# A change to a kernel

A Trainium2 kernel in raw Bass. Each change is traced through the code before it is run; then its result is given, and at the end why.

## The inputs

From the reference program:

~~~python
kernel_name = 'mk_adaln_ffn_d2_seqx_r8_1f5007'
~~~

The reference program's inputs, by name, type and shape:

~~~text
x: float32 [64, 32, 512]
cond_128: float32 [64, 128]
fside_S_0: float32 [32]
L0_cond_weight: float32 [32, 8, 9]
L0_cond_c_weight: float32 [32, 128]
L0_ffn_weight: float32 [512, 512]
L1_cond_W0: float32 [128, 128]
L1_cond_b0: float32 [128]
L1_cond_W1: float32 [128, 128]
L1_cond_b1: float32 [128]
L1_cond_W2: float32 [128, 8]
L1_cond_b2: float32 [8]
L1_cond_weight: float32 [8, 32, 32, 1]
L1_cond_bias_k: float32 [8, 32]
L1_ffn_kernel: bool [512, 512]
L1_ffn_scale: float32 []
~~~

## The kernel

This version passes the check below.

~~~python
from contextlib import ExitStack
import concourse.bass as bass
from concourse import mybir
P = 128
F32 = mybir.dt.float32
F32R = mybir.dt.float32r
F16 = mybir.dt.float16
U8 = mybir.dt.uint8
ALU = mybir.AluOpType
ACT = mybir.ActivationFunctionType
AX_X = mybir.AxisListType.X
QMAX = 127.0
HALF_BIAS = 1536.0
ROUND = 1.5 * 2.0 ** 23 + 0x6600
TINY = 1.2e-38
def adaln_ffn(nc, x, cond, fside, conv_w, cond_w, ffn0_w, w0, b0, w1, b1, w2, b2, mix_w, mix_b,
              ffn1_w, ffn1_scale, out):
    B, C, L = x.shape
    D = cond.shape[1]
    _, CG, TAPS = conv_w.shape
    G = C // CG
    NK = w2.shape[1]
    NB = P // C
    NT = B // NB
    LC = L // P
    PAD = TAPS // 2
    SH = 2
    MS = (TAPS + 1) // SH
    CH = C // 2
    GH = G // 2
    NR = P // (CH * SH)
    HL = L // SH
    XW = L + 2 * PAD
    OL = P // C
    OH = C // OL
    NQ = B * C // 512
    NX = 2
    NX1 = 6
    NH = 3
    WARM = (11, 2, 2)
    assert D == P and CH * SH == C and NR == 4 and MS * SH == TAPS + 1 and NT == 16 and NQ == 4
    x_rows = x.rearrange("b c l -> (b c) l")
    out_rows = out.rearrange("b c l -> (b c) l")
    with ExitStack() as ctx:
        def sb(name, shape, dt=F32):
            return ctx.enter_context(nc.sbuf_tensor(name, shape, dt))
        def sem(name):
            return ctx.enter_context(nc.semaphore(name))
        ident = sb("ident", [P, P])
        ident_h = sb("ident_h", [P, P], F16)
        ones = sb("ones", [P, P])
        ones_r = sb("ones_r", [2, P], F32R)
        ones_h = sb("ones_h", [P, 512], F16)
        half_col = sb("half_col", [P, 1])
        table_col = sb("table_col", [P, 2])
        group_mask = sb("group_mask", [C, G])
        row_mask = sb("row_mask", [P, 2 * NR])
        low_high = sb("low_high", [P, 2])
        ident_p = sb("ident_p", [P, P], F16)
        conv_raw = sb("conv_raw", [C, CG, TAPS])
        conv_spread = sb("conv_spread", [C, MS, SH, G, CG, SH])
        conv_st = sb("conv_st", [P, MS, CH, SH])
        fside_row = sb("fside_row", [1, C])
        fside_rep = sb("fside_rep", [1, 2, NB, CH, SH])
        bias_col = sb("bias_col", [P, 2, NT])
        cond_raw = sb("cond_raw", [B, D])
        cond_w_raw = sb("cond_w_raw", [C, D])
        cond_T = sb("cond_T", [D, B])
        cond_wT = sb("cond_wT", [D, 2, NB, CH, SH])
        q_raw = sb("q_raw", [P, LC, L])
        q_round = sb("q_round", [P, LC, L])
        q_max = sb("q_max", [P, 3, LC])
        q_inv = sb("q_inv", [P, LC])
        wq = sb("wq", [P, LC, L], F16)
        w_scale = sb("w_scale", [P, L])
        sign_raw = sb("sign_raw", [P, LC, L], U8)
        sign = sb("sign", [P, LC, L], F32R)
        scale_col = sb("scale_col", [P, 1])
        w0_sb = sb("w0_sb", [D, P])
        w1_sb = sb("w1_sb", [P, P])
        w2_sb = sb("w2_sb", [P, NK])
        b0_col = sb("b0_col", [P, 1])
        b1_col = sb("b1_col", [P, 1])
        b2_rows = sb("b2_rows", [B, NK])
        mixk = sb("mixk", [NK, C, C])
        mixb = sb("mixb", [NK, C])
        hid = sb("hid", [P, 2, B])
        att = sb("att", [B, 3, NK])
        att_s = sb("att_s", [B, 4])
        att_T = sb("att_T", [NK, B])
        aggb = sb("aggb", [B, 2, C], F32R)
        aggb_row = sb("aggb_row", [2, B * C], F32R)
        aggb_bc = sb("aggb_bc", [P, NT, P])
        mix = sb("mix", [P, NT, P])
        agg_sb = sb("agg_sb", [2 * C, OH * B])
        xs = sb("xs", [P, NX, 2, NB, XW])
        ysb = sb("ysb", [P, 4, 2, HL])
        row_max = sb("row_max", [P, 2, 2, 2])
        row_swap = sb("row_swap", [P, 2, 2, 2])
        row_both = sb("row_both", [P, 2, 2, 2])
        c_scale = sb("c_scale", [P, 2, 2, 2])
        c_inv = sb("c_inv", [P, 2, 2, 2])
        n_scale = sb("n_scale", [P, 2, 2, 2])
        n_high = sb("n_high", [P, 2, 2])
        a_scale = sb("a_scale", [P, NT])
        rounded = sb("rounded", [P, 4, 2, HL])
        xq = sb("xq", [P, 2, 4 * P], F16)
        xr = sb("xr", [P, 4, L])
        delta = sb("delta", [P, 2, L], F16)
        x1 = sb("x1", [P, NX1, L])
        z = sb("z", [P, 2, L])
        z_hi = sb("z_hi", [P, NH, L], F32R)
        z_lo = sb("z_lo", [P, NH, L], F32R)
        res = sb("res", [P, 4, L])
        ps = ctx.enter_context(nc.psum_tensor("ps", [P, 8, 512], F32))
        Y = [ps[:, r, :] for r in range(NR)]
        TURN, ACC, Z, FIN = ps[:, 4, :], ps[:, 5, :], ps[:, 6, :], ps[:, 7, :]
        SMALL = Z
        QTURN = [TURN, ACC, TURN, ACC]
        SPREAD = [Z, FIN, FIN, FIN]
        LAST = [TURN, ACC]
        WSC = Z
        warm_set = sem("warm_set"); pads_set = sem("pads_set"); consts_set = sem("consts_set")
        ident_part = sem("ident_part"); ident_ready = sem("ident_ready"); ident_h_ready = sem("ident_h_ready")
        mask_part = sem("mask_part"); mask_ready = sem("mask_ready"); gelu_table = sem("gelu_table")
        rowm_part = sem("rowm_part"); rowm_ready = sem("rowm_ready"); low_high_ready = sem("low_high_ready")
        mix_zeroed = sem("mix_zeroed"); sign_ready = sem("sign_ready"); spread_zeroed = sem("spread_zeroed")
        cond_in = sem("cond_in"); cond_w_in = sem("cond_w_in"); conv_in = sem("conv_in"); fside_in = sem("fside_in")
        q_in = [sem(f"q_in{a}") for a in range(LC)]
        sign_in = sem("sign_in"); scale_in = sem("scale_in")
        w0_in = sem("w0_in"); b0_in = sem("b0_in"); w1_in = sem("w1_in"); b1_in = sem("b1_in")
        w2_in = sem("w2_in"); b2_in = sem("b2_in"); mixk_in = sem("mixk_in"); mixb_in = sem("mixb_in")
        cond_turned = sem("cond_turned"); cond_copied = sem("cond_copied")
        spread_ready = sem("spread_ready"); conv_turned = sem("conv_turned"); conv_copied = sem("conv_copied")
        ctx_ready = sem("ctx_ready"); fside_copied = sem("fside_copied"); bias_copied = sem("bias_copied")
        h_mm = sem("h_mm"); h_ready = sem("h_ready")
        logits_mm = sem("logits_mm"); soft_step = sem("soft_step"); exp_ready = sem("exp_ready"); exp_table = sem("exp_table")
        att_ready = sem("att_ready"); att_turned = sem("att_turned"); att_copied = sem("att_copied")
        aggb_mm = sem("aggb_mm"); aggb_hi = sem("aggb_hi"); aggb_lo = sem("aggb_lo"); aggb_rows = sem("aggb_rows")
        agg_mm = sem("agg_mm"); agg_copied = sem("agg_copied"); agg_in = sem("agg_in"); agg_own = sem("agg_own"); agg_spread = sem("agg_spread"); bc_mm = sem("bc_mm"); bc_copied = sem("bc_copied")
        q_maxima = sem("q_maxima"); q_scales = sem("q_scales"); q_floored = sem("q_floored")
        q_inverted = sem("q_inverted"); q_rounded = sem("q_rounded"); q_turned = sem("q_turned")
        wq_ready = sem("wq_ready"); wsc_mm = sem("wsc_mm"); wsc_ready = sem("wsc_ready")
        x_in = [[[sem(f"x_in{s}{q}{h}") for h in range(2)] for q in range(2)] for s in range(NX)]
        xr_in = [sem(f"xr_in{s}") for s in range(4)]
        stored = [sem(f"stored{s}") for s in range(4)]
        conv_done = sem("conv_done"); y_ready = sem("y_ready"); max_done = sem("max_done")
        swap_done = sem("swap_done"); both_done = sem("both_done"); cscale_done = sem("cscale_done")
        cinv_done = sem("cinv_done"); nscale_done = sem("nscale_done"); nhigh_done = sem("nhigh_done")
        ascale_done = sem("ascale_done"); quant_done = sem("quant_done"); turn_done = sem("turn_done")
        xq_ready = sem("xq_ready"); ffn0_done = sem("ffn0_done"); delta_ready = sem("delta_ready")
        x1_ready = sem("x1_ready"); mix_done = sem("mix_done"); z_ready = sem("z_ready")
        hi_ready = sem("hi_ready"); lo_ready = sem("lo_ready"); ffn1_done = sem("ffn1_done")
        res_ready = sem("res_ready")
        def need(eng, s, value):
            if value > 0:
                eng.wait_ge(s, value)
        def slot(t):
            return t // 4 % NX
        def mix_block(b, ol):
            return mix[C * b:C * (b + 1), :, C * b + ol:C * (b + 1):OL]
        def agg_block(b, ol, src=FIN):
            return src[C * ol:C * (ol + 1), :].rearrange("p (o t b) -> p b t o", o=OH, b=NB)[:, b]
        def load_shift(eng, t, s):
            q, h = t // 2 % 2, t % 2
            eng.dma_start(xs[64 * h + s:64 * (h + 1):SH, slot(t), q, :, PAD - s:PAD - s + L],
                          x[NB * t:NB * (t + 1)].rearrange("b c l -> c b l")).then_inc(x_in[slot(t)][q][h], 16)
        block = ctx.enter_context(nc.Block())
        @block.sync
        def _(sp):
            def load_x(t, s):
                need(sp, conv_done, t // 2 - 2 * NX + 1)
                load_shift(sp, t, s)
            def load_rows(t):
                need(sp, x1_ready, t - 3)
                sp.dma_start(xr[:, t % 4, :], x_rows[P * t:P * (t + 1), :]).then_inc(xr_in[t % 4], 16)
            def store_half(t, h):
                half = slice(HL * h, HL * (h + 1))
                sp.wait_ge(res_ready, t + 1 + h)
                sp.dma_start(out_rows[P * t:P * (t + 1), half], res[:, t % 4, half]).then_inc(stored[t % 4], 16)
            def store(t):
                sp.wait_ge(res_ready, t + 1)
                sp.dma_start(out_rows[P * t:P * (t + 1), :], res[:, t % 4, :]).then_inc(stored[t % 4], 16)
            def load_q(a):
                sp.dma_start(q_raw[:, a, :], ffn0_w[P * a:P * (a + 1), :]).then_inc(q_in[a], 16)
            sp.dma_start(conv_raw[:], conv_w).then_inc(conv_in, 16)
            sp.dma_start(w0_sb[:], w0).then_inc(w0_in, 16)
            sp.wait_ge(pads_set, 2)
            load_x(0, 0)
            load_x(0, 1)
            load_x(1, 0)
            load_x(1, 1)
            sp.wait_ge(x_in[0][0][0], 32)
            load_q(0)
            load_q(1)
            sp.wait_ge(x_in[0][0][1], 32)
            load_q(2)
            load_q(3)
            load_x(2, 0)
            sp.wait_ge(q_in[1], 16)
            load_x(2, 1)
            load_x(3, 0)
            sp.wait_ge(q_in[3], 16)
            load_x(3, 1)
            load_x(4, 0)
            sp.wait_ge(x_in[0][1][0], 32)
            load_x(4, 1)
            load_x(5, 0)
            sp.wait_ge(x_in[0][1][1], 32)
            load_x(5, 1)
            load_rows(0)
            load_rows(1)
            sp.wait_ge(x_in[1][0][0], 32)
            sp.dma_start(sign_raw[:], ffn1_w.rearrange("(a p) f -> p a f", p=P)).then_inc(sign_in, 16)
            sp.dma_start(scale_col[:], ffn1_scale.partition_broadcast(P)).then_inc(scale_in, 16)
            load_rows(2)
            sp.wait_ge(x_in[1][0][1], 32)
            load_rows(3)
            load_x(6, 0)
            load_x(6, 1)
            sp.wait_ge(xr_in[2], 16)
            load_x(7, 0)
            load_x(7, 1)
            sp.wait_ge(x_in[1][1][0], 32)
            load_x(8, 0)
            load_x(8, 1)
            sp.wait_ge(x_in[1][1][1], 32)
            load_x(9, 0)
            load_x(9, 1)
            for t in range(4, NT + 5):
                if t < NT:
                    load_rows(t)
                if t + 6 < NT:
                    load_x(t + 6, 0)
                    load_x(t + 6, 1)
                if 0 <= t - 5 < NT - 1:
                    store(t - 5)
            store_half(NT - 1, 0)
            store_half(NT - 1, 1)
            for s in range(4):
                sp.wait_ge(stored[s], 16 * (NT // 4) + (16 if s == 3 else 0))
        @block.tensor
        def _(pe):
            def warm(n, out):
                for _ in range(n):
                    pe.matmul(out, ones_h[:, 0:P], ones_h[:, 0:out.shape[-1]], start=True, stop=True)
            def hidden1():
                pe.wait_ge(w0_in, 16)
                pe.matmul(SMALL[:, 0:B], w0_sb[:], cond_T[:, 0:B], start=True, stop=True).then_inc(h_mm, 1)
            def hidden2():
                pe.wait_ge(h_ready, 1)
                pe.wait_ge(w1_in, 16)
                pe.matmul(SMALL[:, B:2 * B], w1_sb[:], hid[:, 0, :], start=True, stop=True).then_inc(h_mm, 1)
            def logits():
                pe.wait_ge(h_ready, 2)
                pe.wait_ge(w2_in, 16)
                pe.matmul(SMALL[0:B, 2 * B:2 * B + NK], hid[:, 1, :], w2_sb[:], start=True, stop=True)\
                  .then_inc(logits_mm, 1)
            def ffn0_weights(a):
                pe.wait_ge(q_rounded, a + 1)
                need(pe, wq_ready, a - 1)
                for ih in range(2):
                    for p in range(2):
                        first = 4 * P * ih + 2 * p
                        mm = pe.transpose(QTURN[a].bitcast(F16)[:, P * (2 * ih + p):P * (2 * ih + p + 1)],
                                          q_round[:, a, :].bitcast(F16)[:, first:first + 4 * P - 3:4], ident_h[:])
                mm.then_inc(q_turned, 1)
            def ffn0_scales():
                pe.wait_ge(q_scales, 2)
                pe.wait_ge(aggb_lo, 1)
                for a in range(LC):
                    mm = pe.matmul(WSC[:, P * a:P * (a + 1)],
                                   q_max[:, 1, a:a + 1].to_broadcast([P, P]), ident[:],
                                   start=True, stop=True)
                mm.then_inc(wsc_mm, 1)
            def attention():
                pe.wait_ge(att_ready, 1)
                pe.transpose(SMALL[0:NK, 3 * B:4 * B], att[:, 2, :], ident[0:B, 0:B]).then_inc(att_turned, 1)
            def mixing_bias():
                pe.wait_ge(att_copied, 1)
                pe.wait_ge(mixb_in, 16)
                pe.matmul(SMALL[0:B, 4 * B:4 * B + C], att_T[:], mixb[:], start=True, stop=True).then_inc(aggb_mm, 1)
            def mixing_weights(hs):
                pe.wait_ge(mixk_in, 16)
                for h in hs:
                    mm = pe.matmul(FIN[:, B * h:B * (h + 1)],
                                   mixk[:, OL * h:OL * (h + 1), :].rearrange("k o c -> k (o c)"), att_T[:],
                                   start=True, stop=True)
                if h == OH - 1:
                    mm.then_inc(agg_mm, 1)
            def spread_bias(n):
                pe.wait_ge(aggb_rows, 32)
                pe.wait_ge(consts_set, 3)
                need(pe, bc_copied, n)
                pe.matmul(SPREAD[n], ones_r[:], aggb_row[:, 512 * n:512 * (n + 1)], start=True, stop=True).then_inc(bc_mm, 1)
            def conv_inputs(n, qs):
                for q in qs:
                    for h in range(2):
                        pe.wait_ge(x_in[n % NX][q][h], 32 * (n // NX + 1))
                need(pe, y_ready, 2 * (4 * n + 2 * qs[0]))
            def conv_step(n, qs, m):
                for r in range(NR):
                    for j in range(NB):
                        mm = pe.matmul(Y[r][C * j:C * (j + 1), HL * qs[0]:HL * (qs[-1] + 1)],
                                       conv_st[C * r:C * (r + 1), m].rearrange("k o p -> k (o p)"),
                                       xs[C * r:C * (r + 1), n % NX, qs[0]:qs[-1] + 1, j, SH * m:SH * m + L - 1:SH],
                                       start=(m == 0), stop=(m == MS - 1), tile_position=(C * r, C * j))
                return mm
            def turn_tile(t):
                pe.wait_ge(quant_done, t + 1)
                need(pe, xq_ready, t)
                for g in range(2):
                    for ih in range(2):
                        first = 2 * P * ih
                        turned = TURN[:, 2 * P * ih:2 * P * (ih + 1)].rearrange("i (p j g o) -> i g p j o", p=SH, j=NB, g=2)
                        mm = pe.matmul(turned[:, g], rounded[:, t % 4, g, :].bitcast(F16)[:, first:first + 2 * P:2],
                                       ident_p[:], start=True, stop=True)
                mm.then_inc(turn_done, 1)
            def ffn0_tile(t):
                pe.wait_ge(xq_ready, t + 1)
                need(pe, delta_ready, t)
                for c in range(LC):
                    mm = pe.matmul(ACC, xq[:, t % 2, P * c:P * (c + 1)], wq[:, c, :], start=(c == 0), stop=(c == LC - 1))
                mm.then_inc(ffn0_done, 1)
            def mix_tile(t):
                pe.wait_ge(x1_ready, t + 1)
                need(pe, z_ready, t)
                for c in range(LC):
                    mm = pe.matmul(Z[:, P * c:P * (c + 1)], x1[:, t % NX1, P * c:P * (c + 1)], mix[:, t, :],
                                   start=True, stop=True)
                mm.then_inc(mix_done, 1)
            def ffn1_tile(t):
                pe.wait_ge(hi_ready, t + 1)
                need(pe, res_ready, t)
                for c in range(LC):
                    pe.matmul(FIN, z_hi[:, t % NH, P * c:P * (c + 1)], sign[:, c, :], start=(c == 0), stop=False)
                pe.wait_ge(lo_ready, t + 1)
                for c in range(LC):
                    mm = pe.matmul(FIN, z_lo[:, t % NH, P * c:P * (c + 1)], sign[:, c, :], start=False,
                                   stop=(c == LC - 1))
                mm.then_inc(ffn1_done, 1)
            def ffn1_last(t):
                pe.wait_ge(hi_ready, t + 1)
                pe.wait_ge(xq_ready, t + 1)
                pe.wait_ge(delta_ready, t + 1)
                for h in range(2):
                    for c in range(LC):
                        pe.matmul(LAST[h][:, 0:HL], z_hi[:, t % NH, P * c:P * (c + 1)],
                                  sign[:, c, HL * h:HL * (h + 1)], start=(c == 0), stop=False)
                pe.wait_ge(lo_ready, t + 1)
                for h in range(2):
                    for c in range(LC):
                        mm = pe.matmul(LAST[h][:, 0:HL], z_lo[:, t % NH, P * c:P * (c + 1)],
                                       sign[:, c, HL * h:HL * (h + 1)], start=False, stop=(c == LC - 1))
                    mm.then_inc(ffn1_done, 1)
            pe.wait_ge(warm_set, 1)
            warm(WARM[0], Y[0])
            pe.wait_ge(ident_ready, 1)
            pe.wait_ge(cond_in, 16)
            pe.transpose(TURN[:, 0:B], cond_raw[:], ident[0:B, 0:B]).then_inc(cond_turned, 1)
            pe.wait_ge(spread_ready, SH * SH)
            for m in range(MS):
                mm = pe.transpose(ACC[:, C * m:C * (m + 1)], conv_spread[:, m].rearrange("o p g c s -> o (p g c s)"),
                                  ident[0:C, 0:C])
            mm.then_inc(conv_turned, 1)
            pe.wait_ge(cond_copied, 1)
            hidden1()
            pe.wait_ge(cond_w_in, 16)
            pe.transpose(TURN[:, B:B + C], cond_w_raw[:], ident[0:C, 0:C]).then_inc(cond_turned, 1)
            warm(WARM[1], Y[0])
            hidden2()
            warm(WARM[2], Y[0])
            pe.wait_ge(conv_copied, 2 * SH)
            conv_inputs(0, [0])
            conv_step(0, [0], 0)
            logits()
            conv_step(0, [0], 1)
            pe.wait_ge(cond_copied, 3)
            pe.wait_ge(fside_copied, 2)
            for g in range(2):
                pe.matmul(FIN[:, B * g:B * (g + 1)], cond_wT[:, g].rearrange("d j o p -> d (j o p)"), cond_T[:],
                          start=True, stop=False)
                mm = pe.matmul(FIN[:, B * g:B * (g + 1)], fside_rep[:, g].rearrange("a j o p -> a (j o p)"),
                               ones[0:1, 0:B], start=False, stop=True)
            mm.then_inc(ctx_ready, 1)
            conv_step(0, [0], 2)
            conv_step(0, [0], 3)
            attention()
            conv_step(0, [0], 4).then_inc(conv_done, 1)
            mixing_bias()
            pe.wait_ge(bias_copied, NB)
            mixing_weights(range(0, 4))
            pe.wait_ge(ident_h_ready, 2)
            ffn0_weights(0)
            ffn0_weights(1)
            mixing_weights(range(4, OH))
            ffn0_weights(2)
            ffn0_weights(3)
            conv_inputs(0, [1])
            conv_step(0, [1], 0)
            conv_step(0, [1], 1)
            ffn0_scales()
            pe.wait_ge(wq_ready, LC)
            turn_tile(0)
            conv_step(0, [1], 2)
            ffn0_tile(0)
            turn_tile(1)
            conv_step(0, [1], 3)
            conv_step(0, [1], 4).then_inc(conv_done, 1)
            ffn0_tile(1)
            pe.wait_ge(wsc_ready, 1)
            spread_bias(0)
            pe.wait_ge(agg_copied, 1)
            pe.wait_ge(agg_own, 1)
            pe.wait_ge(agg_spread, 2 * NB)
            for t in range(4, NT + 5):
                if t % 2 == 0 and t < NT:
                    conv_inputs(t // 4, [t // 2 % 2])
                    for m in range(MS if t != 6 else 2):
                        mm = conv_step(t // 4, [t // 2 % 2], m)
                    if t != 6:
                        mm.then_inc(conv_done, 1)
                if t == 4:
                    spread_bias(1)
                    mix_tile(0)
                if 2 <= t - 2 < NT:
                    turn_tile(t - 2)
                if t == 4:
                    spread_bias(2)
                if t == 5:
                    pe.wait_ge(bc_copied, 4)
                    pe.wait_ge(sign_ready, 2)
                if 0 <= t - 5 < NT - 1:
                    ffn1_tile(t - 5)
                if t - 5 == NT - 1:
                    ffn1_last(t - 5)
                if t == 6:
                    for m in range(2, MS):
                        mm = conv_step(t // 4, [t // 2 % 2], m)
                    mm.then_inc(conv_done, 1)
                if 2 <= t - 2 < NT:
                    ffn0_tile(t - 2)
                if 1 <= t - 3 < NT:
                    mix_tile(t - 3)
                if t == 4:
                    spread_bias(3)
        @block.vector
        def _(dve):
            dve.memset(xs[:].rearrange("p n q b w -> p (n q b) w")[:, :, 0:PAD], 0.0).then_inc(pads_set, 1)
            dve.memset(xs[:].rearrange("p n q b w -> p (n q b) w")[:, :, PAD + L - 1:XW], 0.0).then_inc(pads_set, 1)
            dve.memset(ones_h[:], 1.0).then_inc(warm_set, 1)
            dve.memset(conv_spread[:].rearrange("o m p g c s -> o (m p g c s)"), 0.0).then_inc(spread_zeroed, 1)
            dve.memset(ones[:], 1.0).then_inc(consts_set, 1)
            dve.memset(ones_r[:].bitcast(F32), 1.0).then_inc(consts_set, 1)
            dve.memset(half_col[:], -HALF_BIAS).then_inc(consts_set, 1)
            def conv_weights():
                dve.wait_ge(mask_ready, 1)
                dve.wait_ge(conv_in, 16)
                dve.wait_ge(spread_zeroed, 1)
                for p in range(SH):
                    for s in range(SH):
                        ms = [m for m in range(MS) if 0 <= SH * m + s - p < TAPS]
                        first = SH * ms[0] + s - p
                        taps = conv_raw[:, :, first:first + SH * len(ms) - 1:SH].rearrange("o c m -> o m c")
                        own = group_mask[:].unsqueeze(1).unsqueeze(3).to_broadcast([C, len(ms), G, CG])
                        dve.tensor_tensor(conv_spread[:, ms[0]:ms[-1] + 1, p, :, :, s],
                                          taps.unsqueeze(2).to_broadcast([C, len(ms), G, CG]), own, ALU.mult)\
                           .then_inc(spread_ready, 1)
            def conv_copy():
                dve.wait_ge(conv_turned, 1)
                for p in range(SH):
                    halves = ACC[64 * p:64 * (p + 1), 0:MS * C].rearrange("k (m h o) -> k m o h", m=MS, h=2)
                    for h in range(2):
                        dve.tensor_reduce(conv_st[64 * h:64 * (h + 1), :, :, p], halves, AX_X, ALU.add)\
                           .then_inc(conv_copied, 1)
            def conv_bias():
                dve.wait_ge(ctx_ready, 1)
                for j in range(NB):
                    dve.tensor_copy(bias_col[C * j:C * (j + 1)],
                                    FIN[C * j:C * (j + 1), 0:2 * B].rearrange("r (g t j) -> r j g t", g=2, j=NB)[:, j])\
                       .then_inc(bias_copied, 1)
            def ffn0_maximum(a):
                dve.wait_ge(q_in[a], 16)
                dve.tensor_reduce(q_max[:, 0, a:a + 1], q_raw[:, a, :], AX_X, ALU.max, apply_absolute_value=True)\
                   .then_inc(q_maxima, 1)
            def ffn0_inverses(h):
                a = slice(2 * h, 2 * h + 2)
                dve.wait_ge(q_maxima, 2 * h + 2)
                dve.tensor_scalar(q_max[:, 2, a], q_max[:, 0, a], 1.0 / QMAX, TINY, ALU.mult, ALU.max).then_inc(q_floored, 1)
                dve.tensor_scalar(q_max[:, 1, a], q_max[:, 0, a], 1.0 / QMAX, None, ALU.mult).then_inc(q_scales, 1)
                dve.wait_ge(q_floored, h + 1)
                dve.reciprocal(q_inv[:, a], q_max[:, 2, a]).then_inc(q_inverted, 1)
            def ffn0_scales():
                dve.wait_ge(wsc_mm, 1)
                dve.tensor_copy(w_scale[:], WSC).then_inc(wsc_ready, 1)
            def softmax_first():
                dve.wait_ge(logits_mm, 1)
                dve.wait_ge(b2_in, 16)
                dve.tensor_tensor(att[:, 0, :], SMALL[0:B, 2 * B:2 * B + NK], b2_rows[:], ALU.add).then_inc(soft_step, 1)
                dve.wait_ge(soft_step, 1)
                dve.tensor_reduce(att_s[:, 0:1], att[:, 0, :], AX_X, ALU.max).then_inc(soft_step, 1)
                dve.wait_ge(soft_step, 2)
                dve.tensor_scalar(att_s[:, 1:2], att_s[:, 0:1], -1.0, None, ALU.mult).then_inc(soft_step, 1)
            def softmax_second():
                dve.wait_ge(exp_ready, 1)
                dve.reciprocal(att_s[:, 3:4], att_s[:, 2:3]).then_inc(soft_step, 1)
                dve.wait_ge(soft_step, 4)
                dve.tensor_scalar(att[:, 2, :], att[:, 1, :], att_s[:, 3:4], None, ALU.mult).then_inc(att_ready, 1)
            def attention_copy():
                dve.wait_ge(att_turned, 1)
                dve.tensor_copy(att_T[:], SMALL[0:NK, 3 * B:4 * B]).then_inc(att_copied, 1)
            def mixed_bias():
                dve.wait_ge(aggb_mm, 1)
                dve.tensor_copy(aggb[:, 0, :], SMALL[0:B, 4 * B:4 * B + C]).then_inc(aggb_hi, 1)
                dve.wait_ge(aggb_hi, 1)
                dve.tensor_tensor(aggb[:, 1, :], SMALL[0:B, 4 * B:4 * B + C], aggb[:, 0, :].bitcast(F32), ALU.subtract)\
                   .then_inc(aggb_lo, 1)
            def mixing_weights(ol):
                dve.wait_ge(mix_zeroed, 1)
                dve.wait_ge(agg_mm, 1)
                for b in range(NB):
                    last = dve.tensor_copy(mix_block(b, ol), agg_block(b, ol))
                last.then_inc(agg_copied, 1)
            def maxima(t):
                q, h = t // 2 % 2, t % 2
                dve.wait_ge(y_ready, 2 * t + 2)
                need(dve, quant_done, t - 3)
                dve.tensor_reduce(row_max[:, q, h, :], ysb[:, t % 4], AX_X, ALU.max, apply_absolute_value=True)\
                   .then_inc(max_done, 1)
            def scales(t, n):
                q, hs = t // 2 % 2, slice(t % 2, t % 2 + n)
                flat = lambda a: a[:, q, hs, :].rearrange("r h g -> r (h g)")
                done = t + n
                dve.wait_ge(max_done, done)
                dve.stream_shuffle(flat(row_swap), flat(row_max), [i ^ 1 for i in range(32)]).then_inc(swap_done, n)
                dve.wait_ge(swap_done, done)
                dve.scalar_tensor_tensor(out=flat(row_both), in0=flat(row_max), scalar=QMAX * TINY, in1=flat(row_swap),
                                         op0=ALU.max, op1=ALU.max).then_inc(both_done, n)
                dve.wait_ge(both_done, done)
                dve.tensor_scalar(flat(c_scale), flat(row_both), 1.0 / QMAX, None, ALU.mult).then_inc(cscale_done, n)
                dve.wait_ge(cscale_done, done)
                dve.reciprocal(flat(c_inv), flat(c_scale)).then_inc(cinv_done, n)
                dve.stream_shuffle(flat(n_scale), flat(c_scale), [2 * (i % 16) for i in range(32)]).then_inc(nscale_done, n)
                dve.wait_ge(nscale_done, done)
                dve.tensor_scalar(n_high[:, q, hs], n_scale[:, q, hs, 1], low_high[:, 1:2], None, ALU.mult)\
                   .then_inc(nhigh_done, n)
                dve.wait_ge(nhigh_done, done)
                dve.scalar_tensor_tensor(out=a_scale[:, t:t + n], in0=n_scale[:, q, hs, 0], scalar=low_high[:, 0:1],
                                         in1=n_high[:, q, hs], op0=ALU.mult, op1=ALU.add).then_inc(ascale_done, n)
            def dequantise(t):
                dve.wait_ge(ffn0_done, t + 1)
                dve.wait_ge(ascale_done, t + 1)
                need(dve, x1_ready, t - 1)
                dve.scalar_tensor_tensor(out=delta[:, t % 2, :], in0=ACC, scalar=a_scale[:, t:t + 1],
                                         in1=w_scale[:], op0=ALU.mult, op1=ALU.mult).then_inc(delta_ready, 1)
            def mix_bias(t):
                dve.wait_ge(mix_done, t + 1)
                dve.wait_ge(bc_copied, t // 4 + 1)
                need(dve, hi_ready, t - 1)
                need(dve, lo_ready, t - 1)
                dve.tensor_tensor(z[:, t % 2, :].rearrange("p (c r) -> p c r", c=LC),
                                  Z.rearrange("p (c r) -> p c r", c=LC),
                                  aggb_bc[:, t:t + 1, :].to_broadcast([P, LC, P]), ALU.add).then_inc(z_ready, 1)
            def result(t):
                dve.wait_ge(ffn1_done, t + 1)
                need(dve, stored[t % 4], 16 * (t // 4))
                dve.scalar_tensor_tensor(out=res[:, t % 4, :], in0=FIN, scalar=scale_col[:, 0:1],
                                         in1=x1[:, t % NX1, :], op0=ALU.mult, op1=ALU.add).then_inc(res_ready, 1)
            def result_half(t, h):
                half = slice(HL * h, HL * (h + 1))
                dve.wait_ge(ffn1_done, t + 1 + h)
                need(dve, stored[t % 4], 16 * (t // 4))
                dve.scalar_tensor_tensor(out=res[:, t % 4, half], in0=LAST[h][:, 0:HL], scalar=scale_col[:, 0:1],
                                         in1=x1[:, t % NX1, half], op0=ALU.mult, op1=ALU.add).then_inc(res_ready, 1)
            conv_weights()
            dve.wait_ge(cond_turned, 1)
            dve.tensor_copy(cond_T[:], TURN[:, 0:B]).then_inc(cond_copied, 1)
            conv_copy()
            dve.wait_ge(cond_turned, 2)
            for g in range(2):
                dve.tensor_copy(cond_wT[:, g], TURN[:, B + CH * g:B + CH * (g + 1)].unsqueeze(1).unsqueeze(3)
                                .to_broadcast([D, NB, CH, SH])).then_inc(cond_copied, 1)
            dve.wait_ge(fside_in, 16)
            for g in range(2):
                dve.tensor_copy(fside_rep[:, g], fside_row[:, CH * g:CH * (g + 1)].unsqueeze(1).unsqueeze(3)
                                .to_broadcast([1, NB, CH, SH])).then_inc(fside_copied, 1)
            dve.wait_ge(rowm_ready, 1)
            dve.tensor_reduce(low_high[:], row_mask[:].rearrange("r (k h) -> r h k", h=2), AX_X, ALU.add)\
               .then_inc(low_high_ready, 1)
            dve.wait_ge(low_high_ready, 1)
            softmax_first()
            softmax_second()
            ffn0_maximum(0)
            conv_bias()
            attention_copy()
            ffn0_maximum(1)
            ffn0_inverses(0)
            ffn0_maximum(2)
            ffn0_maximum(3)
            ffn0_inverses(1)
            mixed_bias()
            maxima(0)
            maxima(1)
            scales(0, 2)
            ffn0_scales()
            dve.wait_ge(wsc_ready, 1)
            dequantise(0)
            mixing_weights(2)
            dequantise(1)
            maxima(2)
            maxima(3)
            scales(2, 2)
            dve.wait_ge(scale_in, 16)
            for t in range(4, NT + 5):
                if 0 <= t - 4 < NT:
                    mix_bias(t - 4)
                if t % 2 == 0 and t < NT:
                    maxima(t)
                if t % 2 == 1 and t < NT - 1:
                    scales(t - 1, 2)
                if 0 <= t - 5 < NT - 1:
                    result(t - 5)
                if t % 2 == 0 and t < NT:
                    maxima(t + 1)
                if 2 <= t - 2 < NT:
                    dequantise(t - 2)
                if t == NT - 2:
                    scales(t, 2)
            result_half(NT - 1, 0)
            result_half(NT - 1, 1)
        @block.scalar
        def _(act):
            act.dma_start(cond_raw[:], cond).then_inc(cond_in, 16)
            act.dma_start(cond_w_raw[:], cond_w).then_inc(cond_w_in, 16)
            act.dma_start(w1_sb[:], w1).then_inc(w1_in, 16)
            act.dma_start(fside_row[:], fside.rearrange("(a c) -> a c", a=1)).then_inc(fside_in, 16)
            act.dma_start(w2_sb[:], w2).then_inc(w2_in, 16)
            act.dma_start(b2_rows[:], b2.partition_broadcast(B)).then_inc(b2_in, 16)
            act.wait_ge(consts_set, 3)
            act.activation(table_col[:, 0:1], half_col[:], ACT.Gelu).then_inc(gelu_table, 1)
            def hidden(n, bias_in, bias):
                act.wait_ge(h_mm, n + 1)
                act.wait_ge(bias_in, 16)
                act.activation(hid[:, n, :], SMALL[:, B * n:B * (n + 1)], ACT.Gelu, bias=bias).then_inc(h_ready, 1)
            def ffn0_weights(a):
                act.wait_ge(q_turned, a + 1)
                act.activation(wq[:, :, P * a:P * (a + 1)],
                               QTURN[a].bitcast(F16)[:, 0:L].rearrange("p (c f) -> p c f", c=LC),
                               ACT.Identity, bias=half_col[:, 0:1]).then_inc(wq_ready, 1)
            def exponentials():
                act.wait_ge(soft_step, 3)
                act.activation(att[:, 1, :], att[:, 0, :], ACT.Exp, bias=att_s[:, 1:2],
                               accum_out=att_s[:, 2:3]).then_inc(exp_ready, 1)
            def mixing_weights():
                act.wait_ge(agg_mm, 1)
                act.activation(agg_sb[:], FIN[0:2 * C], ACT.Copy).then_inc(agg_in, 1)
            def mixing_weights_own(ol):
                act.wait_ge(mix_zeroed, 1)
                act.wait_ge(agg_mm, 1)
                for b in range(NB):
                    last = act.activation(mix_block(b, ol), agg_block(b, ol), ACT.Copy)
                last.then_inc(agg_own, 1)
            def spread_bias(n):
                act.wait_ge(bc_mm, n + 1)
                act.activation(aggb_bc[:, 4 * n:4 * (n + 1), :].rearrange("p t r -> p (t r)"), SPREAD[n], ACT.Copy)\
                   .then_inc(bc_copied, 1)
            def convolved(t, g):
                act.wait_ge(conv_done, t // 2 + 1)
                act.wait_ge(bias_copied, NB)
                need(act, quant_done, t - 3)
                act.activation(ysb[:, t % 4, g, :], Y[2 * (t % 2) + g][:, HL * (t // 2 % 2):HL * (t // 2 % 2 + 1)],
                               ACT.Identity, bias=bias_col[:, g, t:t + 1]).then_inc(y_ready, 1)
            def quantised(t):
                act.wait_ge(turn_done, t + 1)
                need(act, ffn0_done, t - 1)
                act.activation(xq[:, t % 2, :], TURN, ACT.Identity, bias=half_col[:, 0:1])\
                   .then_inc(xq_ready, 1)
            def high_part(t):
                act.wait_ge(z_ready, t + 1)
                need(act, ffn1_done, t - NH + 1)
                act.activation(z_hi[:, t % NH, :], z[:, t % 2, :], ACT.Copy).then_inc(hi_ready, 1)
            hidden(0, b0_in, b0_col[:, 0:1])
            hidden(1, b1_in, b1_col[:, 0:1])
            act.activation(table_col[:, 1:2], half_col[:], ACT.Exp).then_inc(exp_table, 1)
            exponentials()
            convolved(0, 0)
            convolved(0, 1)
            convolved(1, 0)
            convolved(1, 1)
            ffn0_weights(0)
            ffn0_weights(1)
            mixing_weights()
            ffn0_weights(2)
            ffn0_weights(3)
            quantised(0)
            quantised(1)
            convolved(2, 0)
            convolved(2, 1)
            convolved(3, 0)
            convolved(3, 1)
            mixing_weights_own(3)
            spread_bias(0)
            convolved(4, 0)
            spread_bias(1)
            convolved(4, 1)
            quantised(2)
            spread_bias(2)
            high_part(0)
            convolved(5, 0)
            convolved(5, 1)
            spread_bias(3)
            for t in range(5, NT + 5):
                if t % 2 == 0:
                    if 0 <= t - 4 < NT:
                        high_part(t - 4)
                    if t < NT:
                        convolved(t, 0)
                if 2 <= t - 2 < NT:
                    quantised(t - 2)
                if t % 2 != 0 and 0 <= t - 4 < NT:
                    high_part(t - 4)
                if t % 2 == 0 and t < NT:
                    convolved(t, 1)
                    convolved(t + 1, 0)
                    convolved(t + 1, 1)
        @block.gpsimd
        def _(pool):
            nc.gpsimd.memset(ident[:], 0.0).then_inc(ident_part, 1)
            pool.wait_ge(ident_part, 1)
            nc.gpsimd.affine_select(out=ident[:], in_=ident[:], compare_op=ALU.not_equal, fill=1.0, base=0,
                                    pattern=[[-1, P]], channel_multiplier=1).then_inc(ident_ready, 1)
            nc.gpsimd.memset(group_mask[:], 1.0).then_inc(mask_part, 1)
            pool.wait_ge(mask_part, 1)
            nc.gpsimd.affine_select(out=group_mask[:], in_=group_mask[:], compare_op=ALU.is_ge, fill=0.0, base=0,
                                    pattern=[[-CG, G]], channel_multiplier=1).then_inc(mask_part, 1)
            pool.wait_ge(mask_part, 2)
            nc.gpsimd.affine_select(out=group_mask[:], in_=group_mask[:], compare_op=ALU.is_ge, fill=0.0,
                                    base=CG - 1, pattern=[[CG, G]], channel_multiplier=-1).then_inc(mask_ready, 1)
            pool.dma_start(b0_col[:], b0.rearrange("(c a) -> c a", a=1)).then_inc(b0_in, 16)
            pool.dma_start(b1_col[:], b1.rearrange("(c a) -> c a", a=1)).then_inc(b1_in, 16)
            pool.dma_start(mixk[:], mix_w).then_inc(mixk_in, 16)
            pool.dma_start(mixb[:], mix_b).then_inc(mixb_in, 16)
            pool.wait_ge(ident_ready, 1)
            nc.gpsimd.tensor_copy(ident_h[:], ident[:]).then_inc(ident_h_ready, 1)
            nc.gpsimd.tensor_copy(ident_p[:].rearrange("k (p o) -> k p o", p=SH), ident[:].rearrange("k (o p) -> k p o", p=SH))\
              .then_inc(ident_h_ready, 1)
            nc.gpsimd.memset(row_mask[:], 1.0).then_inc(rowm_part, 1)
            pool.wait_ge(rowm_part, 1)
            nc.gpsimd.affine_select(out=row_mask[:], in_=row_mask[:], compare_op=ALU.is_ge, fill=0.0, base=0,
                                    pattern=[[-CH, 2 * NR]], channel_multiplier=1).then_inc(rowm_part, 1)
            pool.wait_ge(rowm_part, 2)
            nc.gpsimd.affine_select(out=row_mask[:], in_=row_mask[:], compare_op=ALU.is_ge, fill=0.0,
                                    base=CH - 1, pattern=[[CH, 2 * NR]], channel_multiplier=-1).then_inc(rowm_ready, 1)
            nc.gpsimd.memset(mix[:], 0.0).then_inc(mix_zeroed, 1)
            for a in range(LC):
                pool.wait_ge(q_inverted, a // 2 + 1)
                nc.gpsimd.tensor_scalar(q_round[:, a, :], q_raw[:, a, :], q_inv[:, a:a + 1], ROUND, ALU.mult, ALU.add)\
                  .then_inc(q_rounded, 1)
            def quantise(t):
                q, h = t // 2 % 2, t % 2
                pool.wait_ge(cinv_done, t + 1)
                pool.wait_ge(y_ready, 2 * t + 2)
                need(pool, turn_done, t - 3)
                for g in range(2):
                    last = nc.gpsimd.tensor_scalar(rounded[:, t % 4, g, :], ysb[:, t % 4, g, :], c_inv[:, q, h, g:g + 1], ROUND,
                                                   ALU.mult, ALU.add)
                last.then_inc(quant_done, 1)
            def signs(h):
                rows = slice(2 * h, 2 * h + 2)
                pool.wait_ge(sign_in, 16)
                nc.gpsimd.tensor_scalar(sign[:, rows], sign_raw[:, rows], 2.0, -1.0, ALU.mult, ALU.add).then_inc(sign_ready, 1)
            def first_sum(t):
                pool.wait_ge(delta_ready, t + 1)
                pool.wait_ge(xr_in[t % 4], 16 * (t // 4 + 1))
                need(pool, res_ready, t - NX1 + 1)
                nc.gpsimd.tensor_tensor(x1[:, t % NX1, :], xr[:, t % 4, :], delta[:, t % 2, :], ALU.add)\
                  .then_inc(x1_ready, 1)
            def low_part(t):
                pool.wait_ge(hi_ready, t + 1)
                need(pool, ffn1_done, t - NH + 1)
                nc.gpsimd.tensor_tensor(z_lo[:, t % NH, :], z[:, t % 2, :], z_hi[:, t % NH, :].bitcast(F32), ALU.subtract)\
                  .then_inc(lo_ready, 1)
            pool.wait_ge(aggb_lo, 1)
            for h in range(2):
                pool.dma_start(aggb_row[h:h + 1, :].bitcast(F32).rearrange("a (b o) -> a b o", b=B),
                               aggb[:, h, :].bitcast(F32)).then_inc(aggb_rows, 16)
            quantise(0)
            quantise(1)
            pool.wait_ge(mix_zeroed, 1)
            pool.wait_ge(agg_in, 1)
            pool.wait_ge(quant_done, 2)
            for ol in range(2):
                for b in range(NB):
                    need(pool, agg_spread, NB * ol + b)
                    nc.gpsimd.tensor_copy(mix_block(b, ol), agg_block(b, ol, agg_sb)).then_inc(agg_spread, 1)
            pool.wait_ge(agg_spread, 2 * NB)
            first_sum(0)
            signs(0)
            first_sum(1)
            signs(1)
            quantise(2)
            quantise(3)
            for t in range(4, NT + 5):
                if 0 <= t - 4 < NT:
                    low_part(t - 4)
                if t % 2 == 1 and t < NT - 1:
                    quantise(t - 1)
                    quantise(t)
                if 2 <= t - 2 < NT:
                    first_sum(t - 2)
                if t in (NT - 2, NT - 1):
                    quantise(t)
_INS = ['x', 'cond_128', 'fside_S_0', 'L0_cond_weight', 'L0_cond_c_weight', 'L0_ffn_weight', 'L1_cond_W0',
        'L1_cond_b0', 'L1_cond_W1', 'L1_cond_b1', 'L1_cond_W2', 'L1_cond_b2', 'L1_cond_weight',
        'L1_cond_bias_k', 'L1_ffn_kernel', 'L1_ffn_scale']
def kernel(**inputs):
    import numpy as _np
    import concourse.bacc as _bacc
    from concourse import mybir as _mybir
    from concourse.bass_utils import run_bass_kernel_spmd as _run
    nc = _bacc.Bacc("TRN2", target_bir_lowering=False, num_devices=1)
    arrays, args = {}, []
    for name in _INS:
        a = _np.ascontiguousarray(inputs[name])
        if name == 'L1_ffn_scale':
            a = a.reshape(1)
        if name == 'L1_cond_weight':
            a = a.reshape(a.shape[:3])
        arrays[f"in_{name}_dram"] = a
        args.append(nc.dram_tensor(f"in_{name}_dram", a.shape, _mybir.dt.from_np(a.dtype), kind="ExternalInput").ap())
    out = nc.dram_tensor("out_0_dram", arrays["in_x_dram"].shape, _mybir.dt.float32, kind="ExternalOutput").ap()
    adaln_ffn(nc, *args, out)
    r = _run(nc, [arrays], core_ids=[0])
    return r.results[0]["out_0_dram"]
~~~

## The check

Each version is built for the chip and then run in the instruction-level simulator with its race detector on. The run must end, and the outputs must be finite and agree with the reference within bounds. A version can fail by a data race, a semaphore race, a deadlock, NaN or inf, wrong values, a read of memory that it has not written, or a refusal by the build. The simulator fills memory that was never written with NaN and refuses most reads of bytes that still belong to an earlier tile. The race detector takes semaphore waits and drains, with what follows from them, as order. Queue order serves between TensorE's matmuls and transposes, except in the row-tile case below; on another engine it does not order a compute instruction's write after an earlier compute instruction's read, whatever the distance. It also counts as data races, when nothing orders them, two engines on one PSUM bank and 32-partition quadrant, reads included; two matmuls from different row tiles of one tiling mode into one bank and quadrant; and two Pool instructions in which different Q7 cores both read or both write the same 16 partitions, the cores being counted from each operand's start partition. A wait on an engine's compute instruction covers its earlier compute instructions. Most reads of SBUF or PSUM bytes last written under another tensor's name are refused, padding included.

## Change 1, to the kernel above

~~~diff
--- before.py
+++ after.py
@@ -37,7 +37,7 @@
     NX = 2
     NX1 = 6
     NH = 3
-    WARM = (11, 2, 2)
+    WARM = (11, 2, 2, 2, 2)
     assert D == P and CH * SH == C and NR == 4 and MS * SH == TAPS + 1 and NT == 16 and NQ == 4
     x_rows = x.rearrange("b c l -> (b c) l")
     out_rows = out.rearrange("b c l -> (b c) l")
@@ -192,8 +192,8 @@
             load_x(1, 1)
             sp.wait_ge(x_in[0][0][0], 32)
             load_q(0)
+            sp.wait_ge(x_in[0][0][1], 32)
             load_q(1)
-            sp.wait_ge(x_in[0][0][1], 32)
             load_q(2)
             load_q(3)
             load_x(2, 0)
@@ -358,6 +358,8 @@
             pe.wait_ge(ident_ready, 1)
             pe.wait_ge(cond_in, 16)
             pe.transpose(TURN[:, 0:B], cond_raw[:], ident[0:B, 0:B]).then_inc(cond_turned, 1)
+            pe.wait_ge(cond_w_in, 16)
+            pe.transpose(FIN[:, 0:C], cond_w_raw[:], ident[0:C, 0:C]).then_inc(cond_turned, 1)
             pe.wait_ge(spread_ready, SH * SH)
             for m in range(MS):
                 mm = pe.transpose(ACC[:, C * m:C * (m + 1)], conv_spread[:, m].rearrange("o p g c s -> o (p g c s)"),
@@ -365,16 +367,8 @@
             mm.then_inc(conv_turned, 1)
             pe.wait_ge(cond_copied, 1)
             hidden1()
-            pe.wait_ge(cond_w_in, 16)
-            pe.transpose(TURN[:, B:B + C], cond_w_raw[:], ident[0:C, 0:C]).then_inc(cond_turned, 1)
             warm(WARM[1], Y[0])
             hidden2()
-            warm(WARM[2], Y[0])
-            pe.wait_ge(conv_copied, 2 * SH)
-            conv_inputs(0, [0])
-            conv_step(0, [0], 0)
-            logits()
-            conv_step(0, [0], 1)
             pe.wait_ge(cond_copied, 3)
             pe.wait_ge(fside_copied, 2)
             for g in range(2):
@@ -383,17 +377,23 @@
                 mm = pe.matmul(FIN[:, B * g:B * (g + 1)], fside_rep[:, g].rearrange("a j o p -> a (j o p)"),
                                ones[0:1, 0:B], start=False, stop=True)
             mm.then_inc(ctx_ready, 1)
-            conv_step(0, [0], 2)
-            conv_step(0, [0], 3)
+            logits()
+            warm(WARM[2], Y[0])
+            pe.wait_ge(conv_copied, 2 * SH)
+            conv_inputs(0, [0])
+            for m in range(MS - 1):
+                conv_step(0, [0], m)
             attention()
             conv_step(0, [0], 4).then_inc(conv_done, 1)
             mixing_bias()
             pe.wait_ge(bias_copied, NB)
+            warm(WARM[3], TURN)
             mixing_weights(range(0, 4))
+            warm(WARM[4], ACC)
+            mixing_weights(range(4, OH))
             pe.wait_ge(ident_h_ready, 2)
             ffn0_weights(0)
             ffn0_weights(1)
-            mixing_weights(range(4, OH))
             ffn0_weights(2)
             ffn0_weights(3)
             conv_inputs(0, [1])
@@ -410,9 +410,6 @@
             ffn0_tile(1)
             pe.wait_ge(wsc_ready, 1)
             spread_bias(0)
-            pe.wait_ge(agg_copied, 1)
-            pe.wait_ge(agg_own, 1)
-            pe.wait_ge(agg_spread, 2 * NB)
             for t in range(4, NT + 5):
                 if t % 2 == 0 and t < NT:
                     conv_inputs(t // 4, [t // 2 % 2])
@@ -421,6 +418,9 @@
                     if t != 6:
                         mm.then_inc(conv_done, 1)
                 if t == 4:
+                    pe.wait_ge(agg_copied, 1)
+                    pe.wait_ge(agg_own, 1)
+                    pe.wait_ge(agg_spread, 2 * NB)
                     spread_bias(1)
                     mix_tile(0)
                 if 2 <= t - 2 < NT:
@@ -575,26 +575,26 @@
             conv_weights()
             dve.wait_ge(cond_turned, 1)
             dve.tensor_copy(cond_T[:], TURN[:, 0:B]).then_inc(cond_copied, 1)
-            conv_copy()
             dve.wait_ge(cond_turned, 2)
             for g in range(2):
-                dve.tensor_copy(cond_wT[:, g], TURN[:, B + CH * g:B + CH * (g + 1)].unsqueeze(1).unsqueeze(3)
+                dve.tensor_copy(cond_wT[:, g], FIN[:, CH * g:CH * (g + 1)].unsqueeze(1).unsqueeze(3)
                                 .to_broadcast([D, NB, CH, SH])).then_inc(cond_copied, 1)
             dve.wait_ge(fside_in, 16)
             for g in range(2):
                 dve.tensor_copy(fside_rep[:, g], fside_row[:, CH * g:CH * (g + 1)].unsqueeze(1).unsqueeze(3)
                                 .to_broadcast([1, NB, CH, SH])).then_inc(fside_copied, 1)
+            conv_copy()
             dve.wait_ge(rowm_ready, 1)
             dve.tensor_reduce(low_high[:], row_mask[:].rearrange("r (k h) -> r h k", h=2), AX_X, ALU.add)\
                .then_inc(low_high_ready, 1)
             dve.wait_ge(low_high_ready, 1)
             softmax_first()
+            conv_bias()
             softmax_second()
             ffn0_maximum(0)
-            conv_bias()
-            attention_copy()
             ffn0_maximum(1)
             ffn0_inverses(0)
+            attention_copy()
             ffn0_maximum(2)
             ffn0_maximum(3)
             ffn0_inverses(1)
@@ -614,9 +614,15 @@
             for t in range(4, NT + 5):
                 if 0 <= t - 4 < NT:
                     mix_bias(t - 4)
+                if t == 6:
+                    result(t - 5)
+                    maxima(t)
+                    dequantise(t - 2)
+                    maxima(t + 1)
+                    continue
                 if t % 2 == 0 and t < NT:
                     maxima(t)
-                if t % 2 == 1 and t < NT - 1:
+                if t % 2 == 1 and t < NT:
                     scales(t - 1, 2)
                 if 0 <= t - 5 < NT - 1:
                     result(t - 5)
@@ -624,8 +630,6 @@
                     maxima(t + 1)
                 if 2 <= t - 2 < NT:
                     dequantise(t - 2)
-                if t == NT - 2:
-                    scales(t, 2)
             result_half(NT - 1, 0)
             result_half(NT - 1, 1)
         @block.scalar
@@ -687,9 +691,9 @@
             convolved(0, 1)
             convolved(1, 0)
             convolved(1, 1)
+            mixing_weights()
             ffn0_weights(0)
             ffn0_weights(1)
-            mixing_weights()
             ffn0_weights(2)
             ffn0_weights(3)
             quantised(0)
@@ -713,10 +717,12 @@
                 if t % 2 == 0:
                     if 0 <= t - 4 < NT:
                         high_part(t - 4)
-                    if t < NT:
+                    if t < NT and t != 6:
                         convolved(t, 0)
                 if 2 <= t - 2 < NT:
                     quantised(t - 2)
+                if t == 6:
+                    convolved(t, 0)
                 if t % 2 != 0 and 0 <= t - 4 < NT:
                     high_part(t - 4)
                 if t % 2 == 0 and t < NT:
~~~

### Trace

1. The hunks, in order.
   - `WARM` grows to five entries.
   - SP: the `x_in[0][0][1]` wait moves ahead of `load_q(1)`.
   - PE: the `cond_w_raw` transpose moves earlier and goes to `FIN[:, 0:C]` instead of TURN.
   - PE: the context matmuls precede `logits()`. Conv steps 0 to 3 follow `logits()` and a warm.
   - PE: warms on TURN and ACC are added. `mixing_weights(range(4, OH))` moves before `ffn0_weights(0)`.
   - PE: the agg_copied, agg_own and agg_spread waits move inside t == 4, after the conv.
   - DVE prologue: `cond_wT` reads FIN; `conv_copy`, `conv_bias` and `attention_copy` move.
   - DVE loop: t = 6 gets its own order, and `scales(14, 2)` moves to t = 15.
   - ACT: `mixing_weights()` precedes `ffn0_weights(0)`. At t = 6, `convolved(6,0)` follows `quantised(4)`.

2. Sizes: C=32, NB=4, B=64, NT=16, L=512, HL=256, OH=8. `WARM[3]` and `WARM[4]` are 2, and `warm` uses `ones_h[:, 0:512]`, which is exactly its width. Each target is one 2 KiB bank, so the matmuls are legal.

3. SP. `x_in[0][0][1]` reaches 32 from `load_x(1,0)` and `load_x(1,1)`, both issued before the wait. Neither depends on a q load, so `q_in[1]` still arrives.

4. The FIN move. PE writes `FIN[:, 0:C]` and increments cond_turned to 2. DVE reads FIN after `wait_ge(cond_turned, 2)` and raises cond_copied to 3. Could PE write FIN during that read? Between them PE writes only ACC (spread transposes), Z (hidden1, hidden2) and Y[0]. The context matmuls follow `pe.wait_ge(cond_copied, 3)`. The two halves `CH * g:CH * (g + 1)` cover columns 0..31, all written by the transpose. This closes.

5. TURN in the prologue. DVE reads `TURN[:, 0:B]` for cond_T. The next TURN write is now `warm(WARM[3], TURN)`, long after PE has waited for cond_copied 3. No other engine has a TURN read outstanding. ACT's first TURN read is `ffn0_weights(0)`, gated by q_turned.

6. ACC in the prologue. `conv_copy` reads ACC on DVE and increments conv_copied four times. PE executes `wait_ge(conv_copied, 2 * SH)` before the conv steps, hence before `warm(WARM[4], ACC)`. The later `ffn0_weights(1)` write into ACC is TensorE after TensorE over full 128-row operands.

7. Can the prologue deadlock? PE's context block needs cond_copied 3 and fside_copied 2. DVE produces them after conv_weights, cond_turned and fside_in, none of which depends on a later PE step. conv_copy then needs conv_turned, raised earlier on PE. softmax_first needs logits_mm; PE issues logits after ctx with h_ready 2 and w2_in. conv_bias needs ctx_ready, already issued. exp_ready needs soft_step 3, made before conv_bias. att_ready then releases `attention()`. PE's mixing_bias waits for att_copied, which DVE gives after maxima 0 and 1 and inverses 0; these need only q_in[0] and q_in[1]. No cycle.

8. Bank Z. ACT's hidden reads are finished at h_ready 2 before logits writes Z. softmax_first's read precedes att_ready. attention_copy's read precedes att_copied, which mixing_bias waits for. ffn0_scales waits for aggb_lo, behind mixed_bias. Each write follows the previous reader.

9. FIN with conv_bias and the mixing products. conv_bias reads `FIN[..., 0:2*B]`; PE waits for bias_copied 4 before mixing. The two mixing ranges write columns 0..255 and 256..511, and only the second reaches `h == OH - 1`, so agg_mm gets one increment covering the earlier matmuls. ACT `mixing_weights()` waits for it. PE needs nothing from ACT between `convolved(1,1)` and that point, so the earlier ACT place does not stall. ACT there reads quadrants 0 and 1; DVE's `mixing_weights(2)` reads quadrant 2 and ACT's own(3) reads quadrant 3. By the PSUM page of the Trainium skill, different quadrants of one bank may be accessed together.

10. The three moved waits. The conv at t = 4 writes Y only, after y_ready 8, so ACT's reads of tiles 0 to 3 are over. `spread_bias(1)` is the first FIN write after the mixing products and `mix_tile(0)` the first mix read; both sit after the waits. agg_spread 8 also implies agg_in, since Pool waited for it. `spread_bias(0)` writes Z, gated by wsc_ready. turn_tile(0), turn_tile(1) and the first ffn0 tiles touch neither FIN nor mix.
    Progress: ACT reaches own(3) after convolved(3,1), which needs conv_done 2, raised earlier. convolved(4,0) needs conv_done 3, raised before the three waits.

11. Pool's spread copies. They wait for mix_zeroed, agg_in and quant_done 2. quantise(1) needs cinv_done 2 from `scales(0, 2)`, which needs y_ready 4. ACT's convolved(0..1) precede the moved `mixing_weights()`, so that chain is met.

12. t = 6. PE issues conv m=0,1, turn_tile(4), ffn1_tile(1), conv m=2..4, ffn0_tile(4), mix_tile(3). DVE: mix_bias(2) needs mix_done 3, from PE t = 5. result(1) needs ffn1_done 2, which needs hi_ready 2 and lo_ready 2 from t = 5 and res_ready 1. maxima(6) needs y_ready 14: ACT does high_part(2), quantised(4) (turn_done 5, before the conv finishes), then convolved(6,0) at conv_done 4. dequantise(4) needs ffn0_done 5, ascale_done 5 (t = 5) and x1_ready 3. maxima(7) needs y_ready 16 and quant_done 4. `continue` skips only duplicates, so every tile is handled once. At t = 7 `scales(6, 2)` finds max_done 8.

13. The tail. At t = 13 scales(12,2) runs as before. At t = 15 DVE runs mix_bias(11), then scales(14,2). Pool at t = 14 does low_part(10), first_sum(12), quantise(14), the last waiting for cinv_done 15. Does mix_bias(11) depend on quantise(14)? It needs mix_done 12, so x1_ready 12 from Pool t = 13, and hi_ready and lo_ready 10, likewise earlier. scales needs max_done 16, where maxima(15) needs quant_done 12. No cycle. PE's turn_tile(14) is at t = 16. Pool at t = 15 waits for delta 14, from dequantise(13) after scales on DVE, with ffn0_tile(13) needing only quant_done 14. The old `c_inv[:, 1]` readers, quantise(10) and quantise(11), are covered by quant_done 12. Later loop trips contain no scales, and ascale_done 16 arrives before dequantise(14).

14. Row tiles. `warm(WARM[2], Y[0])` uses the whole array and the conv steps use 32-row tiles, with each row tile r in its own bank Y[r]. The warm is not another row tile of the conv's tiling mode. The moved cond_w transpose has K=32 but is alone in FIN until DVE has copied it.

15. Forecast: the reordering should hold. The riskiest new access is the cond_w transpose in FIN against the context matmuls, closed by `pe.wait_ge(cond_copied, 3)`. Next come the ACC warm, closed by conv_copied, and FIN reuse, closed by the three moved waits. No failing schedule was found.

Verdict before the run: it passes the check (chance of passing: 88 in 100).

### Result

The version passed the check. It also gave the right result on a Trainium2 chip.

## Why change 1 passed

A near version failed with a data race:

~~~text
PsumBankConflict: PSUM bank conflict (core 0): DVE READ(ps) and the earlier PE WRITE(ps) both use PSUM bank 4, partitions 0-31, and nothing orders them: the earlier instruction is PE instruction #13 and engine DVE is only synchronized with PE instructions through #12.
Prior Instruction I-204 :  PE Matmult wait:S[cond_w_in]>=16 out=[dt.float32@ps_set+2112:[[4096, 128], [1, 32]]] in=[dt.float32@ident_set:[[128, 32], [1, 32]], dt.float32@cond_w_raw_set:[[128, 32], [1, 128]]] start_tensor_calc=True stop_tensor_calc=True is_transpose=True tile_size=(32, 128) tile_position=(0, 0)  update:S[cond_turned]++1
[cut]
~~~

From that version to this one:

~~~diff
--- before.py
+++ after.py
@@ -188,6 +188,6 @@
             sp.wait_ge(pads_set, 2)
             load_x(0, 0)
+            load_x(0, 1)
             load_x(1, 0)
-            load_x(0, 1)
             load_x(1, 1)
             sp.wait_ge(x_in[0][0][0], 32)
@@ -360,5 +360,5 @@
             pe.transpose(TURN[:, 0:B], cond_raw[:], ident[0:B, 0:B]).then_inc(cond_turned, 1)
             pe.wait_ge(cond_w_in, 16)
-            pe.transpose(TURN[:, B:B + C], cond_w_raw[:], ident[0:C, 0:C]).then_inc(cond_turned, 1)
+            pe.transpose(FIN[:, 0:C], cond_w_raw[:], ident[0:C, 0:C]).then_inc(cond_turned, 1)
             pe.wait_ge(spread_ready, SH * SH)
             for m in range(MS):
@@ -578,5 +578,5 @@
             dve.wait_ge(cond_turned, 2)
             for g in range(2):
-                dve.tensor_copy(cond_wT[:, g], TURN[:, B + CH * g:B + CH * (g + 1)].unsqueeze(1).unsqueeze(3)
+                dve.tensor_copy(cond_wT[:, g], FIN[:, CH * g:CH * (g + 1)].unsqueeze(1).unsqueeze(3)
                                 .to_broadcast([D, NB, CH, SH])).then_inc(cond_copied, 1)
             dve.wait_ge(fside_in, 16)
~~~

The change moves the `cond_w_raw` transpose to directly behind the `cond_raw` transpose. DVE may then still be executing `dve.tensor_copy(cond_T[:], TURN[:, 0:B])`, released by `cond_turned` 1. The new target `FIN[:, 0:C]` is bank 7, so this write does not meet that read.

The near version keeps the early position but writes `TURN[:, B:B + C]`. That is bank 4, the bank DVE reads, in other columns. The message names PE instruction #13, waiting for `cond_w_in`, with output offset 2112 = 4 x 512 + 64, and DVE synchronized only through #12. The message does not print the DVE instruction; the `cond_T` copy is the likely one. The rule is in the check's statement and the PSUM page: two engines conflict by bank and 32-partition quadrant, so disjoint columns do not help.

In the kernel before the change the TURN target was safe, because `pe.wait_ge(cond_copied, 1)` and `hidden1()` came before the transpose.

The FIN target is itself protected afterwards: DVE reads it behind `dve.wait_ge(cond_turned, 2)`, and PE writes FIN again only after `pe.wait_ge(cond_copied, 3)`. This version also gave the right result on the chip; the near version on a chip is not run. The near diff's load order is not in the message.

The trace in hindsight. Steps 4 and 5 decided it together: step 4 follows the transpose into FIN up to the `cond_copied` 3 wait, and step 5 shows that no TURN write remains near the `cond_T` read. Neither says outright that the early position would collide in TURN, though step 5 gives the needed fact.

Step 13 is false where it says "ffn0_tile(13) needing only quant_done 14". The code waits for `xq_ready` 14 and `delta_ready` 13; `quant_done` 14 is reached through `turn_tile(13)`. Those come from trips that do not need `quantise(14)`, so the conclusion of no cycle stands, and the passing run agrees with it. No step rested on left-out lines.

To carry over. When a TensorE write is moved ahead of a wait on another engine's copy, check whether its target shares a PSUM bank and quadrant with that copy's source; different columns of the bank do not separate them.
